# A change to a kernel

A Trainium2 kernel in raw Bass. Each change is traced through the code before it is run; then its result is given, and at the end why.

## The inputs

From the reference program:

~~~python
kernel_name = 'mk_seq_preln_d1_jaxref_r8_8eff33'
~~~

The reference program's inputs, by name, type and shape:

~~~text
L0_attn_x: float32 [8, 256, 128]
L0_attn_Wq: float32 [128, 128]
L0_attn_bq: float32 [128]
L0_attn_Wk: float32 [128, 128]
L0_attn_bk: float32 [128]
L0_attn_Wv: float32 [128, 128]
L0_attn_bv: float32 [128]
L0_attn_Wo: float32 [128, 128]
L0_attn_bo: float32 [128]
L0_ffn_w_router: float32 [128, 8]
L0_ffn_w1: float32 [8, 128, 512]
L0_ffn_b1: float32 [8, 512]
L0_ffn_w2: float32 [8, 512, 128]
L0_ffn_b2: float32 [8, 128]
~~~

## The kernel

This version passes the check below. Parts that the changes do not touch are left out, as marked.

~~~python
import concourse.bass as bass
from concourse import mybir
from contextlib import ExitStack
BATCHES, T, D = 8, 256, 128
HEADS, HD = 16, 8
TILES = T // 128
TOKENS = BATCHES * T
EXPERTS, HIDDEN, TOPK = 8, 512, 2
CAPACITY = int(1.5 * 4 * 256 * TOPK / EXPERTS)
SLOT_TILES = CAPACITY // 128
CHUNKS = HIDDEN // 128
SLOTS = EXPERTS * CAPACITY
ROW = D + 2
NOWHERE = 1 << 20
EPS = 1e-5
HALF = HEADS // 2
PART_ROWS = 96
SCORE_ROWS = PART_ROWS + 2
W_Q, W_K, W_QS, W_KS, W_V, W_O, W_R = 0, 128, 256, 384, 512, 640, 768
W_BIAS = W_R + EXPERTS
W_BV = W_BIAS + 4
W_COLS = W_BV + 1
C_ID, C_COS, C_SIN, C_UP, C_IOTA = 0, 128, 128 + T, 128 + 2 * T, 256 + 2 * T
C_TOK = C_IOTA + TILES * TOPK * EXPERTS
C_COLS = C_TOK + TILES
V_STEP = 265
V_BASE = [V_STEP * i - 9 * (i % 2) for i in range(4)]
V_COLS = 4 * V_STEP
FIRST, LAST = 1, 4
LOGITS, POS = 256, 320
XT_H = 1
SEAM = 8
DVE_LINKS, POOL_LINKS = 28, 6
class Count:
    def __init__(self, per_round):
        self.value, self.offset, self.per_round = 0, 0, per_round
    def in_loop(self):
        return not isinstance(self.offset, int)
    def next(self):
        self.value += 1
        return self.value + self.offset
def build(nc, x, wts, cst, bo, w1, b1, w2, b2, out, rows):
    fp32, fp32r, bf16 = mybir.dt.float32, mybir.dt.float32r, mybir.dt.bfloat16
    i32, u32 = mybir.dt.int32, mybir.dt.uint32
    ALU, ACT, AX = mybir.AluOpType, mybir.ActivationFunctionType, mybir.AxisListType
    ctx = ExitStack()
    with ctx:
        def sb(name, shape, dt=fp32):
            return ctx.enter_context(nc.sbuf_tensor(name, shape, dt))
        def sem(name):
            return ctx.enter_context(nc.semaphore(name))
        bank = [ctx.enter_context(nc.psum_tensor(f"bank{i}", [128, 512], fp32)) for i in range(8)]
        score_ps, max_ps, pv_ps = bank[0:2], bank[2:4], bank[4]
        psA, psB, psC = bank[5], bank[6], bank[7]
        W = sb("W", [128, W_COLS])
        C = sb("C", [128, C_COLS])
# ... lines 57 to 60 left out
        before = sb("before", [128, 128], bf16)
        every = sb("every", [128, 128], bf16)
        minus_half = sb("minus_half", [128, TILES])
        blank = sb("blank", [128, SLOTS // 256, ROW])
        ident = C[:, C_ID:C_ID + 128]
        def logits(t):
            return psC[:, LOGITS + EXPERTS * t:LOGITS + EXPERTS * t + EXPERTS]
# ... lines 68 to 77 left out
        QK = [sb(f"QK{p}", [SCORE_ROWS, HEADS, 2, T], fp32r) for p in range(2)]
        VA = sb("VA", [128, 2, V_COLS])
        negmax = sb("negmax", [128, 2, TILES, HALF])
        mparts = sb("mparts", [128, 2, TILES, 2, HALF], fp32r)
        mT = sb("mT", [2 * HALF, 2, T], fp32r)
        P = sb("P", [128, 8, 2 * T])
        O = sb("O", [128, 2, T])
        rsum = sb("rsum", [128, TILES * 8, 2])
        On = sb("On", [128, TILES, D])
        OT = sb("OT", [128, T])
        xres = sb("xres", [128, TILES, D])
        xbias = sb("xbias", [128, TILES, D])
        x1 = sb("x1", [128, TILES, D])
        stats2 = sb("stats2", [128, TILES, 6])
        mv2 = sb("mv2", [128, TILES, 2])
        rstd2 = sb("rstd2", [128, TILES])
        pay = sb("pay", [128, 2, TOPK, TILES, ROW])
        xn2T = sb("xn2T", [128, T])
        best = sb("best", [128, TILES, 8])
        besti = sb("besti", [128, TILES, 8], u32)
        choice = sb("choice", [128, TILES, TOPK])
        gap = sb("gap", [128, TILES])
        e2 = sb("e2", [128, TILES])
        den = sb("den", [128, TILES])
        onehot = sb("onehot", [128, TILES, TOPK, EXPERTS])
        chosen = sb("chosen", [128, TILES, EXPERTS], bf16)
        seen = sb("seen", [128, TILES + 1, EXPERTS], bf16)
        hit = sb("hit", [128, TILES, TOPK, EXPERTS])
        slot = sb("slot", [128, TILES, TOPK])
        over = sb("over", [128, TILES, TOPK])
        base = sb("base", [128, TILES, TOPK])
        dest = sb("dest", [128, 2, TILES, TOPK], i32)
        tok = sb("tok", [128, TILES])
        w1s = sb("w1s", [128, 2, HIDDEN])
# ... lines 112 to 125 left out
        stats1_ok, xn1_ok = sem("stats1_ok"), sem("xn1_ok")
        xT_ps, xT_ok, qk_ps, qs_ps, qk_ev, qs_ev = (sem(n) for n in ("xT_ps", "xT_ok", "qk_ps", "qs_ps", "qk_ev", "qs_ev"))
        v_ps, v_ok, rope_ok, hi_ok, parts_ok = (sem(n) for n in ("v_ps", "v_ok", "rope_ok", "hi_ok", "parts_ok"))
        moved = [sem("moved0"), sem("moved1")]
        max_ps_ok, max_ok, mparts_ok, mT_ps, mT_ok = (sem(n) for n in ("max_ps_ok", "max_ok", "mparts_ok", "mT_ps", "mT_ok"))
        max_in = [sem("max_in0"), sem("max_in1")]
        score_ok, prob_ok, pv_ok, O_ok = sem("score_ok"), sem("prob_ok"), sem("pv_ok"), sem("O_ok")
        Otr_ok, On_ok, OT_ps, OT_ok, y_ok = (sem(n) for n in ("Otr_ok", "On_ok", "OT_ps", "OT_ok", "y_ok"))
        xbias_ok, x1_ok, rstd1_ok, rstd2_ok, xn2_ok = (
            sem(n) for n in ("xbias_ok", "x1_ok", "rstd1_ok", "rstd2_ok", "xn2_ok"))
        tail_dma = sem("tail_dma")
        xn2T_ps, xn2T_ok, logit_ok, gap_ok, e2_ok, chosen_ok = (
            sem(n) for n in ("xn2T_ps", "xn2T_ok", "logit_ok", "gap_ok", "e2_ok", "chosen_ok"))
        pos_ok, slot_ok, pay_ok, rows2_ok = (sem(n) for n in ("pos_ok", "slot_ok", "pay_ok", "rows2_ok"))
        sent = [sem("sent0"), sem("sent1")]
        w_in, xe_in = [sem(f"w_in{n}") for n in range(2)], [sem(f"xe_in{n}") for n in range(4)]
        xeT_ps, xeT_ok, h_ps, hA_ok, hV_ok, ye_ps, yb_ok, yg_ok, added = (
            sem(n) for n in ("xeT_ps", "xeT_ok", "h_ps", "hA_ok", "hV_ok", "ye_ps", "yb_ok", "yg_ok", "added"))
        dve_chain, pool_chain = sem("dve_chain"), sem("pool_chain")
        dve_passed, pool_passed = sem("dve_passed"), sem("pool_passed")
        def steps(engine, late, early, count=None):
            rounds = (LAST - FIRST + 1) // 2
            for s in range(-4, FIRST):
                late(s, s)
                early(s + 1, s + 1)
            before_loop = count.value if count else 0
            with engine.Fori(0, rounds) as i:
                round_of[0] = i
                if count:
                    count.offset = i * count.per_round
                for j in range(2):
                    late(FIRST + 2 * i + j, FIRST + j)
                    early(FIRST + 2 * i + j + 1, FIRST + j + 1)
            round_of[0] = 0
            if count:
                assert count.value - before_loop == count.per_round, count.value - before_loop
                count.offset, count.value = 0, before_loop + rounds * count.per_round
            for s in range(LAST + 1, BATCHES + 1):
                late(s, s)
                early(s + 1, s + 1)
        def by_heads(heads):
            return (lambda s, k: heads(s, k, range(SEAM, HEADS))), (lambda s, k: heads(s, k, range(SEAM)))
        def live(like, b):
            return 0 <= like + b < BATCHES
        round_of = [0]
        def pair(s, k, b):
            return (k + b) // 2 + 1 + round_of[0]
        def atleast(engine, semaphore, value, like):
            assert like or isinstance(round_of[0], int)
            if like > 0:
                engine.wait_ge(semaphore, value)
        def apart(engine, passed):
            if not isinstance(round_of[0], int):
                engine.sem_inc(passed, 1)
        free_from_start = {"pe": (Otr_ok, OT_ps), "dve": (x1_ok, slot_ok), "pool": (xbias_ok, pay_ok)}
        block = ctx.enter_context(nc.Block())
        @block.sync
        def _(sp):
            def x_rows(b):
                return x[bass.ds(b * T, T), :].rearrange("(t p) d -> p t d", p=128)
            sp.dma_start(xin[:, 0], x_rows(0)).then_inc(x_in[0], 16)
# ... lines 187 to 192 left out
            def load_expert(e, j):
                sp.dma_start(w1s[:, j], w1[bass.ds(e * D, D), :]).then_inc(w_in[j], 16)
                sp.dma_start(w2s[:, j], w2[bass.ds(e * HIDDEN, HIDDEN), :].rearrange("(c p) d -> p c d", p=128)
                             ).then_inc(w_in[j], 16)
                sp.dma_start(b1s[:, j], b1[bass.ds(e * 128, 128), :]).then_inc(w_in[j], 16)
                sp.dma_start(b2s[:, j], b2[bass.ds(e, 1), :].rearrange("a d -> (a d)").partition_broadcast(128)
                             ).then_inc(w_in[j], 16)
            def moves(s, k):
                def move(half, b, kb):
                    p = kb % 2
                    if isinstance(b, int) and b < 2:
                        sp.wait_ge(zero_ok[p], half + 1)
                    atleast(sp, score_ok, (b - 2) * HEADS + (half + 1) * HALF, kb - 1)
                    sp.wait_ge(parts_ok, b + 1)
                    a, z = 64 * half, 64 * half + 64
                    for n, (lo, st) in enumerate([(0, 2), (0, 3), (1, 1)]):
                        sp.dma_start(QK[p][n * HD:(n + 1) * HD, half * HALF:(half + 1) * HALF].bitcast(fp32),
                                     parts[a:z, p, lo:lo + st + 1:st, :].bitcast(fp32)).then_inc(moved[half], 16)
                def move_max(half, b, kb):
                    p = kb % 2
                    sp.wait_ge(mT_ok, 2 * b + half + 1)
                    sp.dma_start(QK[p][PART_ROWS:SCORE_ROWS, half * HALF:(half + 1) * HALF, 0].bitcast(fp32),
                                 mT[:, half].bitcast(fp32)).then_inc(max_in[half], 16)
                return move, move_max
            def early(s, k):
                move, move_max = moves(s, k)
                if live(k, -1):
                    sp.wait_ge(xbias_ok, s)
                    sp.dma_start(xres[:], x_rows(s - 1)).then_inc(tail_dma, 16)
                if live(k, 1):
                    move(1, s + 1, k + 1)
                if live(k, 0):
                    move_max(1, s, k)
            def late(s, k):
                move, move_max = moves(s, k)
                if 1 <= k + 3 < BATCHES:
                    atleast(sp, xn1_ok, s + 2, k + 2)
                    sp.dma_start(xin[:, (k + 3) % 2], x_rows(s + 3)).then_inc(x_in[(k + 3) % 2], 16)
                if live(k, 2):
                    move(0, s + 2, k + 2)
                if live(k, 1):
                    move_max(0, s + 1, k + 1)
                if live(k, -1):
                    sp.wait_ge(x1_ok, s + 1)
                    sp.dma_start(out[bass.ds((s - 1) * T, T), :].rearrange("(t p) d -> p t d", p=128),
                                 x1[:]).then_inc(tail_dma, 16)
                if k == BATCHES - 2:
                    for e in range(2):
                        load_expert(e, e)
            steps(sp, late, early)
            for parity in range(2):
                sp.wait_ge(sent[parity], 16 + 16 * TILES * TOPK * BATCHES // 2)
            def load_rows(e, p):
                sp.dma_start(xe[:, p], rows[bass.ds(e * CAPACITY, CAPACITY), :].rearrange("(t p) r -> p t r", p=128)
                             ).then_inc(xe_in[p], 16)
            for e in range(4):
                load_rows(e, e)
            def refill(e):
                sp.wait_ge(ye_ps, e + 1)
                sp.wait_ge(yb_ok, e + 1)
                load_expert(e + 2, e % 2)
            for e in range(EXPERTS - 2):
                refill(e)
                if e < EXPERTS - 4:
                    sp.wait_ge(added, 16 * SLOT_TILES * (e + 1))
                    load_rows(e + 4, e)
            sp.wait_ge(added, 16 * SLOT_TILES * EXPERTS)
        @block.tensor
        def _(pe):
# ... lines 262 to 265 left out
            pe.wait_ge(bv_ok, 1)
            mm(psC[:, 0:D], bv_rep[:], W[:, W_O:W_O + D], start=True, stop=True).then_inc(bias_ps, 1)
            pe.wait_ge(cst_in, 16)
            def heads(s, k, run):
                p = k % 2
                def x_transpose():
                    pe.wait_ge(xn1_ok, s + 3)
                    atleast(pe, mT_ok, 2 * s + 1, k + 1)
                    for t in range(TILES):
                        i = tr(psB[:, 128 * t:128 * t + 128], xn1[:, p, t], ident)
                    i.then_inc(xT_ps, 1)
                def project(ps, cols, wait_bank, done):
                    pe.wait_ge(xT_ok, s + 3)
                    wait_bank()
                    for n, c in enumerate(cols):
                        i = mm(ps[:, T * n:T * n + T], W[:, c:c + 128], xT[:, p], start=True, stop=True)
                    i.then_inc(done, 1)
                def project_v():
                    if live(k, 2):
                        pe.wait_ge(qk_ev, s + 3)
                    for t in range(TILES):
                        i = mm(psB[:, 128 * t:128 * t + 128], xT[:, 1 - p, 128 * t:128 * t + 128],
                               W[:, W_V:W_V + 128], start=True, stop=True)
                    i.then_inc(v_ps, 1)
                def max_transpose(half, b, kb, ps):
                    pe.wait_ge(mparts_ok, 2 * b + half + 1)
                    for t in range(TILES):
                        i = tr(ps[0:2 * HALF, 128 * t:128 * t + 128],
                               mparts[:, half, t].rearrange("p a h -> p (a h)").bitcast(fp32), ident)
                    i.then_inc(mT_ps, 1)
                def max_scores(h):
                    g = (s + 1) * HEADS + h
                    if h % HALF == 0:
                        pe.wait_ge(moved[h // HALF], 48 * (s + 2))
                    atleast(pe, max_ok, g - 1, (k + 1) * HEADS + h - 1)
                    for t in range(TILES):
                        i = mm(max_ps[h % 2][:, T * t:T * t + T], QK[1 - p][0:PART_ROWS, h, 0, 128 * t:128 * t + 128],
                               QK[1 - p][0:PART_ROWS, h, 1, :], start=True, stop=True)
                    i.then_inc(max_ps_ok, 1)
                def scores(h):
                    g = s * HEADS + h
                    if h % HALF == 0:
                        pe.wait_ge(max_in[h // HALF], 16 * (s + 1))
                    atleast(pe, prob_ok, g - 1, k * HEADS + h - 1)
                    for t in range(TILES):
                        i = mm(score_ps[h % 2][:, T * t:T * t + T], QK[p][0:SCORE_ROWS, h, 1, 128 * t:128 * t + 128],
                               QK[p][0:SCORE_ROWS, h, 0, :], start=True, stop=True)
                    i.then_inc(score_ok, 1)
                def values(b, kb, n):
                    grp, pos = n // 2, n % 2
                    pe.wait_ge(prob_ok, b * HEADS + 4 * n + 4)
                    if n == 0:
                        pe.wait_ge(v_ok, b + 1)
# ... lines 319 to 327 left out
                def o_transpose():
                    pe.wait_ge(O_ok, s)
                    pe.wait_ge(slot_ok, s)
                    for t in range(TILES):
                        for g in range(2):
                            i = tr(psC[:, 256 * t + 128 * g:256 * t + 128 * g + 128],
                                   O[:, g, 128 * t:128 * t + 128], ident)
                    i.then_inc(Otr_ok, 1)
                def on_transpose():
                    pe.wait_ge(On_ok, s)
                    for t in range(TILES):
                        i = tr(psC[:, 128 * t:128 * t + 128], On[:, t], ident)
                    i.then_inc(OT_ps, 1)
                def project_out():
                    pe.wait_ge(OT_ok, s)
                    for t in range(TILES):
                        i = mm(psC[:, 128 * t:128 * t + 128], OT[:, 128 * t:128 * t + 128], W[:, W_O:W_O + D],
                               start=True, stop=True)
                    i.then_inc(y_ok, 1)
                def xn2_transpose():
                    pe.wait_ge(xn2_ok, s - 1)
                    for t in range(TILES):
                        i = tr(psC[:, 128 * t:128 * t + 128], pay[:, p, 0, t, 0:D], ident)
                    i.then_inc(xn2T_ps, 1)
                def router():
                    pe.wait_ge(xn2T_ok, s - 1)
                    for t in range(TILES):
                        i = mm(logits(t), xn2T[:, 128 * t:128 * t + 128], W[:, W_R:W_R + EXPERTS], start=True, stop=True)
                    i.then_inc(logit_ok, 1)
                def positions():
                    pe.wait_ge(chosen_ok, s - 1)
                    mm(psC[:, POS:POS + TILES * EXPERTS], before[:], chosen[:].rearrange("p t e -> p (t e)"),
                       start=True, stop=False)
                    mm(psC[:, POS:POS + TILES * EXPERTS], every[:], seen[:, 0:TILES].rearrange("p t e -> p (t e)"),
                       start=False, stop=True).then_inc(pos_ok, 1)
                for h in run:
                    if live(k, 0):
                        scores(h)
                    if live(k, 1):
                        max_scores(h)
                    if k == 0 and h == 0:
# ... lines 369 to 404 left out
            steps(pe, *by_heads(heads))
            pe.wait_ge(prob_ok, BATCHES * HEADS)
            pe.wait_ge(max_ok, BATCHES * HEADS)
            pe.wait_ge(mT_ok, 2 * BATCHES)
            pe.wait_ge(O_ok, BATCHES)
            def gather(e, r, q):
                pe.wait_ge(xe_in[q], 16 * (r + 1))
                pe.wait_ge(xeT_ok, e)
                for t in range(SLOT_TILES):
                    last = tr(bank[4][:, 128 * t:128 * t + 128], xe[:, q, t, 0:D], ident)
                last.then_inc(xeT_ps, 1)
            def expert(e, r, q, after):
                j = q % 2
                pe.wait_ge(w_in[j], 64 * (2 * r + q // 2 + 1))
                pe.wait_ge(xeT_ok, e + 1)
                for c in range(CHUNKS):
                    mm(bank[c][:, 0:CAPACITY], w1s[:, j, 128 * c:128 * c + 128], xeT[:, j], start=True, stop=True
                       ).then_inc(h_ps, 1)
                if after:
                    gather(e + 1, r + (q + 1) // 4, (q + 1) % 4)
                pe.wait_ge(yb_ok, e)
                for t in range(SLOT_TILES):
                    for c in range(CHUNKS):
                        if t == 0:
                            pe.wait_ge(hV_ok if c % 2 else hA_ok, 2 * e + c // 2 + 1)
                        last = mm(bank[5][:, 128 * t:128 * t + 128], hT[:, c, 128 * t:128 * t + 128],
                                  w2s[:, j, c], start=(c == 0), stop=(c == CHUNKS - 1))
                last.then_inc(ye_ps, 1)
            gather(0, 0, 0)
            for r in range(EXPERTS // 4):
                for q in range(4):
                    expert(4 * r + q, r, q, 4 * r + q < EXPERTS - 1)
        @block.scalar
        def _(act):
            fn = nc.scalar.activation
            act.wait_ge(wts_in, 16)
            act.wait_ge(va_set, 1)
            def heads(s, k, run):
                p = k % 2
                def probs(h):
                    g = s * HEADS + h
                    act.wait_ge(score_ok, g + 1)
                    if h % 4 == 0:
                        atleast(act, pv_ok, 4 * s + h // 4 - 1, 4 * k + h // 4 - 1)
                    fn(P[:, h % 8], score_ps[h % 2][:], ACT.Exp, scale=float(HD) ** -0.5).then_inc(prob_ok, 1)
                def copy_max(half, b, ps):
                    act.wait_ge(mT_ps, 2 * b + half + 1)
                    atleast(act, max_in[half], 16 * b, k + 1 - half)
                    fn(mT[:, half], ps[0:2 * HALF, 0:T], ACT.Copy).then_inc(mT_ok, 1)
                def copy_x():
                    act.wait_ge(xT_ps, s + 3)
                    atleast(act, v_ps, s + 1, k + 1)
                    fn(xT[:, p], psB[:, 0:T], ACT.Copy).then_inc(xT_ok, 1)
                def copy_v():
                    act.wait_ge(v_ps, s + 2)
                    atleast(act, pv_ok, 4 * s, k)
                    v = VA[:, 1 - p].rearrange("p (i r) -> p i r", r=V_STEP)[:, :, 0:256]
                    fn(v.rearrange("p i (g c) -> p i g c", c=32)[:, :, :, 0:HD],
                       psB[:, 0:2 * 128].rearrange("p (i g c) -> p i g c", i=4, c=HD), ACT.Copy).then_inc(v_ok, 1)
                def copy_o():
                    act.wait_ge(pv_ok, 4 * s)
                    act.wait_ge(Otr_ok, s)
                    fn(O[:].rearrange("p g t -> p (g t)"), pv_ps[:], ACT.Copy).then_inc(O_ok, 1)
                def copy_on():
                    act.wait_ge(OT_ps, s + 1)
                    fn(OT[:], psC[:, 0:T], ACT.Copy).then_inc(OT_ok, 1)
                def copy_xn2():
                    act.wait_ge(xn2T_ps, s - 1)
                    fn(xn2T[:], psC[:, 0:T], ACT.Copy).then_inc(xn2T_ok, 1)
                def second_rows():
                    act.wait_ge(xn2_ok, s - 1)
                    fn(pay[:, p, 1, :, 0:D], pay[:, p, 0, :, 0:D], ACT.Copy).then_inc(rows2_ok, 1)
                def exp_gap():
                    act.wait_ge(gap_ok, s - 1)
                    fn(e2[:], gap[:], ACT.Exp).then_inc(e2_ok, 1)
                for h in run:
                    if live(k, 0):
                        probs(h)
                    if h == 1 and live(k, -1):
                        copy_o()
                    if h == XT_H + 1 and live(k, 2):
                        copy_x()
                    if h == 2 and live(k, 0):
                        copy_max(1, s, psA)
                    if h == 1 and live(k, -2):
                        copy_xn2()
                    if h == 3 and live(k, -2):
                        second_rows()
                    if h == 5 and live(k, -2):
                        exp_gap()
                    if h == 10 and live(k, -1):
                        copy_on()
                    if h == 9 and live(k, 1):
                        copy_v()
                    if h == 12 and live(k, 1):
                        copy_max(0, s + 1, psB)
            steps(act, *by_heads(heads))
            def expert(e, j):
                act.wait_ge(xeT_ps, e + 1)
                fn(xeT[:, j], bank[4][:, 0:CAPACITY], ACT.Copy).then_inc(xeT_ok, 1)
                for c in (0, 2):
                    act.wait_ge(h_ps, 4 * e + c + 1)
                    act.wait_ge(ye_ps, e)
                    fn(hT[:, c], bank[c][:, 0:CAPACITY], ACT.Relu, bias=b1s[:, j, c:c + 1]).then_inc(hA_ok, 1)
            for e in range(EXPERTS):
                expert(e, e % 2)
        @block.vector
        def _(dve):
            V = nc.vector
            count = Count(DVE_LINKS)
            def link(ins, alone=False):
                ins.then_inc(dve_chain, 1)
                dve.wait_ge(dve_chain, count.next())
                if alone:
                    apart(dve, dve_passed)
            for free in free_from_start["dve"]:
                dve.sem_inc(free, 1)
            V.memset(ones[:], 1.0).then_inc(ones_set, 1)
            V.memset(QK[1][0:PART_ROWS, 0:HALF].bitcast(fp32), 0.0).then_inc(zero_ok[1], 1)
            link(V.memset(VA[:], 0.0))
            for p in range(2):
# ... lines 526 to 530 left out
            def first_constants():
                dve.wait_ge(wts_in, 16)
                V.tensor_copy(bv_rep[:], W[:, W_BV:W_BV + 1].to_broadcast([128, 128])).then_inc(bv_ok, 1)
                V.memset(every[:], 1.0)
                V.tensor_copy(before[:], C[:, C_UP:C_UP + 128]).then_inc(before_ok, 1)
            def second_constants():
                dve.wait_ge(bias_ps, 1)
                dve.wait_ge(bo_in, 16)
                V.tensor_tensor(attn_bias[:], psC[:, 0:D], bo_all[:], ALU.add).then_inc(attn_bias_ok, 1)
            def heads(s, k, run):
                p = k % 2
                def reduce(h):
                    g = (s + 1) * HEADS + h
                    dve.wait_ge(max_ps_ok, g + 1)
                    V.tensor_reduce(negmax[:, h // HALF, :, h % HALF],
                                    max_ps[h % 2][:].rearrange("p (t k) -> p t k", t=TILES),
                                    axis=AX.X, op=ALU.max, negate=True).then_inc(max_ok, 1)
                def split_max(half):
                    dve.wait_ge(max_ok, (s + 1) * HEADS + (half + 1) * HALF)
                    atleast(dve, mT_ps, 2 * (s + 1) + half - 1, k + 1)
                    link(V.tensor_copy(mparts[:, half, :, 0], negmax[:, half]))
                    V.tensor_tensor(mparts[:, half, :, 1], negmax[:, half], mparts[:, half, :, 0].bitcast(fp32),
                                    ALU.subtract).then_inc(mparts_ok, 1)
                def norm1_stats():
                    b = (k + 3) % 2
                    dve.wait_ge(x_in[b], 16 * pair(s, k, 3))
                    atleast(dve, xn1_ok, s + 2, k + 2)
                    for t in range(TILES):
                        i = V.bn_stats(stats1[:, b, t], xin[:, b, t])
                    link(i, True)
                    for t in range(TILES):
                        i = V.bn_aggr(mv1[:, b, t], stats1[:, b, t])
                    i.then_inc(stats1_ok, 1)
                def norm1():
                    b = (k + 3) % 2
                    dve.wait_ge(rstd1_ok, s + 4)
                    atleast(dve, xT_ps, s + 2, k + 2)
                    for t in range(TILES):
                        i = V.tensor_scalar(xn1[:, b, t], xin[:, b, t], mv1[:, b, t, 0:1], rstd1[:, b, t:t + 1],
                                            ALU.subtract, ALU.mult)
                    i.then_inc(xn1_ok, 1)
                def norm2():
                    dve.wait_ge(rstd2_ok, s)
                    for t in range(TILES):
                        i = V.tensor_scalar(pay[:, 1 - p, 0, t, 0:D], x1[:, t], mv2[:, t, 0:1], rstd2[:, t:t + 1],
                                            ALU.subtract, ALU.mult)
                    i.then_inc(xn2_ok, 1)
                def rotate(ps, ready, first, table, into, done):
                    dve.wait_ge(ready, s + 3)
                    atleast(dve, rope_ok, s + 2, k + 2)
                    for n in range(2):
                        i = V.scalar_tensor_tensor(
                            out=into[:, n], in0=ps[:, T * n:T * n + T],
                            scalar=W[:, W_BIAS + first + n:W_BIAS + first + n + 1], in1=C[:, table:table + T],
                            op0=ALU.add, op1=ALU.mult)
                    i.then_inc(done, 1)
                def normalise():
                    dve.wait_ge(Otr_ok, s + 1)
                    o = psC[:].rearrange("p (a c) -> p a c", c=32)[:, :, 0:18].rearrange("p a (b r) -> p a b r", r=9)
                    link(V.reciprocal(rsum[:].unsqueeze(3), o[:, :, :, HD:HD + 1]))
                    dve.wait_ge(OT_ps, s)
                    V.tensor_tensor(On[:].rearrange("p t (a b d) -> p (t a) b d", b=2, d=HD), o[:, :, :, 0:HD],
                                    rsum[:].unsqueeze(3).to_broadcast([128, TILES * 8, 2, HD]), ALU.mult
                                    ).then_inc(On_ok, 1)
                def residual():
                    dve.wait_ge(y_ok, s)
                    dve.wait_ge(xbias_ok, s + 1)
                    dve.wait_ge(tail_dma, 16 * (2 * s - 1))
                    dve.wait_ge(pay_ok, s)
                    link(V.tensor_tensor(x1[:], psC[:, 0:T].rearrange("p (t d) -> p t d", t=TILES), xbias[:], ALU.add))
                    for t in range(TILES):
                        i = V.bn_stats(stats2[:, t], x1[:, t])
                    link(i, True)
                    for t in range(TILES):
                        i = V.bn_aggr(mv2[:, t], stats2[:, t])
                    i.then_inc(x1_ok, 1)
                def choose():
                    dve.wait_ge(logit_ok, s - 1)
                    apart(dve, dve_passed)
                    for t in range(TILES):
                        i = V.max(best[:, t], logits(t))
                    link(i, True)
                    for t in range(TILES):
                        i = V.max_index(besti[:, t], best[:, t], logits(t))
                    V.tensor_tensor(gap[:], best[:, :, 1], best[:, :, 0], ALU.subtract).then_inc(gap_ok, 1)
                    dve.wait_ge(gap_ok, s - 1)
                    link(V.tensor_copy(choice[:], besti[:, :, 0:TOPK]))
                    link(V.tensor_tensor(
                        onehot[:], choice[:].unsqueeze(3).to_broadcast([128, TILES, TOPK, EXPERTS]),
                        C[:, C_IOTA:C_IOTA + TILES * TOPK * EXPERTS].rearrange("p (t k e) -> p t k e", t=TILES, k=TOPK),
                        ALU.is_equal))
                    link(V.tensor_tensor(chosen[:], onehot[:, :, 0], onehot[:, :, 1], ALU.add))
                    link(V.tensor_tensor(seen[:, 1], seen[:, 0], chosen[:, 0], ALU.add))
                    V.tensor_tensor(seen[:, 2], seen[:, 1], chosen[:, 1], ALU.add).then_inc(chosen_ok, 1)
                def place():
                    dve.wait_ge(pos_ok, s - 1)
                    dve.wait_ge(e2_ok, s - 1)
                    dve.wait_ge(pay_ok, s)
                    for t in range(TILES):
                        i = V.tensor_tensor(
                            hit[:, t], onehot[:, t],
                            psC[:, POS + EXPERTS * t:POS + EXPERTS * t + EXPERTS].unsqueeze(1).to_broadcast(
                                [128, TOPK, EXPERTS]), ALU.mult)
                    link(i)
                    V.tensor_reduce(slot[:], hit[:], axis=AX.X, op=ALU.add)
                    V.tensor_copy(seen[:, 0], seen[:, 2])
                    link(V.tensor_scalar(den[:], e2[:], 1.0, None, ALU.add))
                    V.tensor_scalar(over[:], slot[:], float(CAPACITY), float(NOWHERE), ALU.is_ge, ALU.mult)
                    V.scalar_tensor_tensor(out=base[:], in0=choice[:], scalar=float(CAPACITY), in1=slot[:],
                                           op0=ALU.mult, op1=ALU.add)
                    link(V.reciprocal(pay[:, p, 0, :, D:D + 1], den[:].unsqueeze(2)))
                    V.tensor_tensor(dest[:, p], base[:], over[:], ALU.add)
                    V.tensor_tensor(pay[:, p, 1, :, D], pay[:, p, 0, :, D], e2[:], ALU.mult).then_inc(slot_ok, 1)
                for h in run:
                    if live(k, 1):
                        reduce(h)
                        if h % HALF == HALF - 1:
                            split_max(h // HALF)
                    if h == 2 and live(k, -2):
                        choose()
                    if h == XT_H + 2 and live(k, 2):
                        rotate(psB, qk_ps, 0, C_COS, rot1, qk_ev)
                    if h == XT_H + 3 and live(k, 2):
                        rotate(psA, qs_ps, 2, C_SIN, rot2, qs_ev)
# ... lines 655 to 658 left out
                    if h == 9 and live(k, 3):
# ... lines 660 to 662 left out
                        if k == -2:
                            second_constants()
                            V.memset(QK[1][0:PART_ROWS, HALF:HEADS].bitcast(fp32), 0.0).then_inc(zero_ok[1], 1)
                    if h == 11 and live(k, 3):
                        norm1()
                    if h == 12 and live(k, -1):
                        residual()
                    if h == 14 and live(k, -1):
                        norm2()
            steps(dve, *by_heads(heads), count)
            def expert(e, j):
                for c in (1, 3):
                    dve.wait_ge(h_ps, 4 * e + c + 1)
                    dve.wait_ge(ye_ps, e)
                    V.tensor_scalar(hT[:, c], bank[c][:, 0:CAPACITY], b1s[:, j, c:c + 1], 0.0, ALU.add, ALU.max
                                    ).then_inc(hV_ok, 1)
                dve.wait_ge(ye_ps, e + 1)
                dve.wait_ge(yg_ok, e)
                V.tensor_tensor(yb[:], bank[5][:, 0:CAPACITY].rearrange("p (t d) -> p t d", d=D),
                                b2s[:, j].unsqueeze(1).to_broadcast([128, SLOT_TILES, D]), ALU.add
                                ).then_inc(yb_ok, 1)
# ... lines 684 to 686 left out
        def _(pool):
            G = nc.gpsimd
            count = Count(POOL_LINKS)
            def link(ins):
                ins.then_inc(pool_chain, 1)
                pool.wait_ge(pool_chain, count.next())
                apart(pool, pool_passed)
            for free in free_from_start["pool"]:
                pool.sem_inc(free, 1)
            G.memset(QK[0][0:PART_ROWS, 0:HALF].bitcast(fp32), 0.0).then_inc(zero_ok[0], 1)
            link(G.memset(minus_half[:], -0.5))
            def inverse_deviation(mv, rstd, done):
                link(G.tensor_scalar(rstd, mv[:, :, 1], 1.0, EPS, ALU.mult, ALU.add))
                G.tensor_tensor(rstd, rstd, minus_half[:], ALU.pow).then_inc(done, 1)
            def norm1(s, k):
                b = (k + 3) % 2
                pool.wait_ge(stats1_ok, s + 4)
                apart(pool, pool_passed)
                inverse_deviation(mv1[:, b], rstd1[:, b], rstd1_ok)
            def split_rope(s, k):
                p = k % 2
                pool.wait_ge(qk_ev, s + 3)
                pool.wait_ge(qs_ev, s + 3)
                G.tensor_tensor(rope[:], rot1[:], rot2[:], ALU.add).then_inc(rope_ok, 1)
                for half in range(2):
                    atleast(pool, moved[half], 48 * (s + 1), k + 1)
                pool.wait_ge(rope_ok, s + 3)
                apart(pool, pool_passed)
                G.tensor_scalar(parts[:, p, 0:4:2], rope[:], 1.0, 0.0, ALU.mult, ALU.add).then_inc(hi_ok, 1)
                pool.wait_ge(hi_ok, s + 3)
                G.tensor_tensor(parts[:, p, 1:4:2], rope[:], parts[:, p, 0:4:2].bitcast(fp32), ALU.subtract
                                ).then_inc(parts_ok, 1)
            def add_residual(s, k):
                pool.wait_ge(tail_dma, 16 * (2 * s - 1))
                pool.wait_ge(x1_ok, s)
                if k == 1:
                    pool.wait_ge(attn_bias_ok, 1)
                G.tensor_tensor(xbias[:], xres[:], attn_bias[:].unsqueeze(1).to_broadcast([128, TILES, D]), ALU.add
                                ).then_inc(xbias_ok, 1)
            def norm2(s, k):
                p = (k - 1) % 2
                pool.wait_ge(x1_ok, s + 1)
                pool.wait_ge(sent[p], 16 + 16 * TILES * TOPK * pair(s, k, -3))
                if k == 1:
                    pool.wait_ge(sent[1 - p], 16)
                apart(pool, pool_passed)
                inverse_deviation(mv2[:], rstd2[:], rstd2_ok)
                link(G.tensor_copy(pay[:, p, :, :, D + 1].bitcast(i32), tok[:].unsqueeze(1).to_broadcast(
                    [128, TOPK, TILES])))
                G.tensor_scalar(tok[:], tok[:], 1.0, float(T), ALU.mult, ALU.add).then_inc(pay_ok, 1)
            def dispatch(s, k, t):
                p = k % 2
                if t == 0:
                    pool.wait_ge(slot_ok, s)
                    pool.wait_ge(rows2_ok, s - 1)
                    apart(pool, pool_passed)
                for c in range(TOPK):
                    G.indirect_dma_start(
                        out=rows, out_offset=bass.IndirectOffsetOnAxis(ap=dest[:, p, t, c:c + 1], axis=0),
                        in_=pay[:, p, c, t], in_offset=None, bounds_check=SLOTS - 1, oob_is_err=False,
                    ).then_inc(sent[p], 16)
            def early(s, k):
                if live(k, -1):
                    add_residual(s, k)
                if live(k, 2):
                    split_rope(s, k)
                if live(k, -2):
                    dispatch(s, k, 0)
                    dispatch(s, k, 1)
            def late(s, k):
                if live(k, 3):
                    norm1(s, k)
                if live(k, -1):
                    norm2(s, k)
                if k == -3:
                    G.memset(QK[0][0:PART_ROWS, HALF:HEADS].bitcast(fp32), 0.0).then_inc(zero_ok[0], 1)
                    link(G.memset(blank[:], 0.0))
                    G.memset(blank[:, :, D + 1:D + 2].bitcast(i32), NOWHERE).then_inc(blank_set, 1)
                    pool.wait_ge(blank_set, 1)
                    for n in range(2):
                        G.dma_start(rows.rearrange("(n p r) d -> n p r d", n=2, p=128)[n],
                                    blank[:, 0:SLOTS // 256]).then_inc(sent[n], 16)
                    pool.wait_ge(cst_in, 16)
                    link(G.tensor_copy(tok[:], C[:, C_TOK:C_TOK + TILES]))
            steps(pool, late, early, count)
            pool.wait_ge(tail_dma, 16 * 2 * BATCHES)
            def expert(e, q):
                pool.wait_ge(yb_ok, e + 1)
                G.tensor_tensor(yg[:, q % 2], yb[:], xe[:, q, :, D:D + 1].to_broadcast([128, SLOT_TILES, D]), ALU.mult
                                ).then_inc(yg_ok, 1)
                pool.wait_ge(yg_ok, e + 1)
                atleast(pool, added, 16 * SLOT_TILES * e, e)
                for t in range(SLOT_TILES):
                    G.indirect_dma_start(
                        out=out, out_offset=bass.IndirectOffsetOnAxis(ap=xe[:, q, t, D + 1:D + 2].bitcast(i32), axis=0),
                        in_=yg[:, q % 2, t], in_offset=None, bounds_check=TOKENS - 1, oob_is_err=False,
                        compute_op=ALU.add).then_inc(added, 16)
            for e in range(EXPERTS):
                expert(e, e % 4)
def kernel(**inputs):
# ... lines 787 to 803 left out
    row_feature = np.tile(np.repeat(np.arange(HD), HALF), 2)
    part = np.arange(128)
    cst = np.concatenate([
        np.eye(128), cos.T[row_feature], sin.T[row_feature], part[:, None] < part[None, :],
        np.tile(np.arange(EXPERTS), (128, TILES * TOPK)), part[:, None] + 128 * np.arange(TILES)[None, :],
    ], axis=1).astype(np.float32)
# ... lines 810 to 817 left out
    args = {n: nc.dram_tensor(n, a.shape, mybir.dt.from_np(a.dtype), kind="ExternalInput").ap()
            for n, a in arrays.items()}
    out = nc.dram_tensor("out", (TOKENS, D), mybir.dt.float32, kind="ExternalOutput").ap()
    rows = nc.dram_tensor("rows", (SLOTS, ROW), mybir.dt.float32, kind="Internal").ap()
# ... lines 822 to 825 left out
~~~

## The check

Each version is built for the chip and then run in the instruction-level simulator with its race detector on. The run must end, and the outputs must be finite and agree with the reference within bounds. A version can fail by a data race, a semaphore race, a deadlock, NaN or inf, wrong values, a read of memory that it has not written, or a refusal by the build. The simulator fills memory that was never written with NaN and refuses most reads of bytes that still belong to an earlier tile. The race detector takes semaphore waits and drains, with what follows from them, as order. Queue order serves between TensorE's matmuls and transposes, except in the row-tile case below; on another engine it does not order a compute instruction's write after an earlier compute instruction's read, whatever the distance. It also counts as data races, when nothing orders them, two engines on one PSUM bank and 32-partition quadrant, reads included; two matmuls from different row tiles of one tiling mode into one bank and quadrant; and two Pool instructions in which different Q7 cores both read or both write the same 16 partitions, the cores being counted from each operand's start partition. A wait on an engine's compute instruction covers its earlier compute instructions. Most reads of SBUF or PSUM bytes last written under another tensor's name are refused, padding included.

## Change 1, to the kernel above

~~~diff
--- before.py
+++ after.py
@@ -30,7 +30,7 @@
 LOGITS, POS = 256, 320
 XT_H = 1
 SEAM = 8
-DVE_LINKS, POOL_LINKS = 28, 6
+DVE_LINKS, POOL_LINKS = 14, 10
 class Count:
     def __init__(self, per_round):
         self.value, self.offset, self.per_round = 0, 0, per_round
@@ -95,13 +95,12 @@
         xn2T = sb("xn2T", [128, T])
         best = sb("best", [128, TILES, 8])
         besti = sb("besti", [128, TILES, 8], u32)
-        choice = sb("choice", [128, TILES, TOPK])
         gap = sb("gap", [128, TILES])
         e2 = sb("e2", [128, TILES])
         den = sb("den", [128, TILES])
-        onehot = sb("onehot", [128, TILES, TOPK, EXPERTS])
-        chosen = sb("chosen", [128, TILES, EXPERTS], bf16)
-        seen = sb("seen", [128, TILES + 1, EXPERTS], bf16)
+        onehot = sb("onehot", [128, TILES, TOPK, EXPERTS], bf16)
+        chosen = sb("chosen", [128, EXPERTS])
+        seen = sb("seen", [128, EXPERTS], bf16)
         hit = sb("hit", [128, TILES, TOPK, EXPERTS])
         slot = sb("slot", [128, TILES, TOPK])
         over = sb("over", [128, TILES, TOPK])
@@ -131,8 +130,8 @@
         max_in = [sem("max_in0"), sem("max_in1")]
         score_ok, prob_ok, pv_ok, O_ok = sem("score_ok"), sem("prob_ok"), sem("pv_ok"), sem("O_ok")
         Otr_ok, On_ok, OT_ps, OT_ok, y_ok = (sem(n) for n in ("Otr_ok", "On_ok", "OT_ps", "OT_ok", "y_ok"))
-        xbias_ok, x1_ok, rstd1_ok, rstd2_ok, xn2_ok = (
-            sem(n) for n in ("xbias_ok", "x1_ok", "rstd1_ok", "rstd2_ok", "xn2_ok"))
+        xbias_ok, x1_ok, stats2_ok, rstd1_ok, rstd2_ok, xn2_ok = (
+            sem(n) for n in ("xbias_ok", "x1_ok", "stats2_ok", "rstd1_ok", "rstd2_ok", "xn2_ok"))
         tail_dma = sem("tail_dma")
         xn2T_ps, xn2T_ok, logit_ok, gap_ok, e2_ok, chosen_ok = (
             sem(n) for n in ("xn2T_ps", "xn2T_ok", "logit_ok", "gap_ok", "e2_ok", "chosen_ok"))
@@ -177,7 +176,7 @@
         def apart(engine, passed):
             if not isinstance(round_of[0], int):
                 engine.sem_inc(passed, 1)
-        free_from_start = {"pe": (Otr_ok, OT_ps), "dve": (x1_ok, slot_ok), "pool": (xbias_ok, pay_ok)}
+        free_from_start = {"pe": (Otr_ok, OT_ps), "act": (x1_ok,), "dve": (xn2_ok, slot_ok), "pool": (xbias_ok, pay_ok)}
         block = ctx.enter_context(nc.Block())
         @block.sync
         def _(sp):
@@ -340,12 +339,14 @@
                     i.then_inc(OT_ps, 1)
                 def project_out():
                     pe.wait_ge(OT_ok, s)
-                    for t in range(TILES):
-                        i = mm(psC[:, 128 * t:128 * t + 128], OT[:, 128 * t:128 * t + 128], W[:, W_O:W_O + D],
-                               start=True, stop=True)
+                    pe.wait_ge(xbias_ok, s + 1)
+                    for t in range(TILES):
+                        y = psC[:, 128 * t:128 * t + 128]
+                        mm(y, OT[:, 128 * t:128 * t + 128], W[:, W_O:W_O + D], start=True, stop=False)
+                        i = mm(y, ident, xbias[:, t], start=False, stop=True)
                     i.then_inc(y_ok, 1)
                 def xn2_transpose():
-                    pe.wait_ge(xn2_ok, s - 1)
+                    pe.wait_ge(xn2_ok, s)
                     for t in range(TILES):
                         i = tr(psC[:, 128 * t:128 * t + 128], pay[:, p, 0, t, 0:D], ident)
                     i.then_inc(xn2T_ps, 1)
@@ -356,10 +357,14 @@
                     i.then_inc(logit_ok, 1)
                 def positions():
                     pe.wait_ge(chosen_ok, s - 1)
-                    mm(psC[:, POS:POS + TILES * EXPERTS], before[:], chosen[:].rearrange("p t e -> p (t e)"),
-                       start=True, stop=False)
-                    mm(psC[:, POS:POS + TILES * EXPERTS], every[:], seen[:, 0:TILES].rearrange("p t e -> p (t e)"),
-                       start=False, stop=True).then_inc(pos_ok, 1)
+                    for t in range(TILES):
+                        at = psC[:, POS + EXPERTS * t:POS + EXPERTS * t + EXPERTS]
+                        i = mm(at, every[:], seen[:], start=True, stop=False)
+                        for c in range(TOPK):
+                            for u in range(t):
+                                mm(at, every[:], onehot[:, u, c], start=False, stop=False)
+                            i = mm(at, before[:], onehot[:, t, c], start=False, stop=(c == TOPK - 1))
+                    i.then_inc(pos_ok, 1)
                 for h in run:
                     if live(k, 0):
                         scores(h)
@@ -437,6 +442,8 @@
         @block.scalar
         def _(act):
             fn = nc.scalar.activation
+            for free in free_from_start["act"]:
+                act.sem_inc(free, 1)
             act.wait_ge(wts_in, 16)
             act.wait_ge(va_set, 1)
             def heads(s, k, run):
@@ -471,8 +478,13 @@
                 def copy_xn2():
                     act.wait_ge(xn2T_ps, s - 1)
                     fn(xn2T[:], psC[:, 0:T], ACT.Copy).then_inc(xn2T_ok, 1)
+                def copy_x1():
+                    act.wait_ge(y_ok, s)
+                    act.wait_ge(xn2_ok, s)
+                    act.wait_ge(tail_dma, 16 * (2 * s - 1))
+                    fn(x1[:].rearrange("p t d -> p (t d)"), psC[:, 0:T], ACT.Copy).then_inc(x1_ok, 1)
                 def second_rows():
-                    act.wait_ge(xn2_ok, s - 1)
+                    act.wait_ge(xn2_ok, s)
                     fn(pay[:, p, 1, :, 0:D], pay[:, p, 0, :, 0:D], ACT.Copy).then_inc(rows2_ok, 1)
                 def exp_gap():
                     act.wait_ge(gap_ok, s - 1)
@@ -498,6 +510,8 @@
                         copy_v()
                     if h == 12 and live(k, 1):
                         copy_max(0, s + 1, psB)
+                    if h == 12 and live(k, -1):
+                        copy_x1()
             steps(act, *by_heads(heads))
             def expert(e, j):
                 act.wait_ge(xeT_ps, e + 1)
@@ -542,15 +556,11 @@
                 def reduce(h):
                     g = (s + 1) * HEADS + h
                     dve.wait_ge(max_ps_ok, g + 1)
+                    if h % HALF == 0:
+                        atleast(dve, mparts_ok, 2 * (s + 1) + h // HALF - 1, k + 1)
                     V.tensor_reduce(negmax[:, h // HALF, :, h % HALF],
                                     max_ps[h % 2][:].rearrange("p (t k) -> p t k", t=TILES),
                                     axis=AX.X, op=ALU.max, negate=True).then_inc(max_ok, 1)
-                def split_max(half):
-                    dve.wait_ge(max_ok, (s + 1) * HEADS + (half + 1) * HALF)
-                    atleast(dve, mT_ps, 2 * (s + 1) + half - 1, k + 1)
-                    link(V.tensor_copy(mparts[:, half, :, 0], negmax[:, half]))
-                    V.tensor_tensor(mparts[:, half, :, 1], negmax[:, half], mparts[:, half, :, 0].bitcast(fp32),
-                                    ALU.subtract).then_inc(mparts_ok, 1)
                 def norm1_stats():
                     b = (k + 3) % 2
                     dve.wait_ge(x_in[b], 16 * pair(s, k, 3))
@@ -571,6 +581,7 @@
                     i.then_inc(xn1_ok, 1)
                 def norm2():
                     dve.wait_ge(rstd2_ok, s)
+                    dve.wait_ge(x1_ok, s + 1)
                     for t in range(TILES):
                         i = V.tensor_scalar(pay[:, 1 - p, 0, t, 0:D], x1[:, t], mv2[:, t, 0:1], rstd2[:, t:t + 1],
                                             ALU.subtract, ALU.mult)
@@ -592,18 +603,15 @@
                     V.tensor_tensor(On[:].rearrange("p t (a b d) -> p (t a) b d", b=2, d=HD), o[:, :, :, 0:HD],
                                     rsum[:].unsqueeze(3).to_broadcast([128, TILES * 8, 2, HD]), ALU.mult
                                     ).then_inc(On_ok, 1)
-                def residual():
+                def norm2_stats():
                     dve.wait_ge(y_ok, s)
-                    dve.wait_ge(xbias_ok, s + 1)
-                    dve.wait_ge(tail_dma, 16 * (2 * s - 1))
                     dve.wait_ge(pay_ok, s)
-                    link(V.tensor_tensor(x1[:], psC[:, 0:T].rearrange("p (t d) -> p t d", t=TILES), xbias[:], ALU.add))
-                    for t in range(TILES):
-                        i = V.bn_stats(stats2[:, t], x1[:, t])
+                    for t in range(TILES):
+                        i = V.bn_stats(stats2[:, t], psC[:, D * t:D * t + D])
                     link(i, True)
                     for t in range(TILES):
                         i = V.bn_aggr(mv2[:, t], stats2[:, t])
-                    i.then_inc(x1_ok, 1)
+                    i.then_inc(stats2_ok, 1)
                 def choose():
                     dve.wait_ge(logit_ok, s - 1)
                     apart(dve, dve_passed)
@@ -614,14 +622,10 @@
                         i = V.max_index(besti[:, t], best[:, t], logits(t))
                     V.tensor_tensor(gap[:], best[:, :, 1], best[:, :, 0], ALU.subtract).then_inc(gap_ok, 1)
                     dve.wait_ge(gap_ok, s - 1)
-                    link(V.tensor_copy(choice[:], besti[:, :, 0:TOPK]))
-                    link(V.tensor_tensor(
-                        onehot[:], choice[:].unsqueeze(3).to_broadcast([128, TILES, TOPK, EXPERTS]),
+                    V.tensor_tensor(
+                        onehot[:], besti[:, :, 0:TOPK].unsqueeze(3).to_broadcast([128, TILES, TOPK, EXPERTS]),
                         C[:, C_IOTA:C_IOTA + TILES * TOPK * EXPERTS].rearrange("p (t k e) -> p t k e", t=TILES, k=TOPK),
-                        ALU.is_equal))
-                    link(V.tensor_tensor(chosen[:], onehot[:, :, 0], onehot[:, :, 1], ALU.add))
-                    link(V.tensor_tensor(seen[:, 1], seen[:, 0], chosen[:, 0], ALU.add))
-                    V.tensor_tensor(seen[:, 2], seen[:, 1], chosen[:, 1], ALU.add).then_inc(chosen_ok, 1)
+                        ALU.is_equal).then_inc(chosen_ok, 1)
                 def place():
                     dve.wait_ge(pos_ok, s - 1)
                     dve.wait_ge(e2_ok, s - 1)
@@ -633,19 +637,18 @@
                                 [128, TOPK, EXPERTS]), ALU.mult)
                     link(i)
                     V.tensor_reduce(slot[:], hit[:], axis=AX.X, op=ALU.add)
-                    V.tensor_copy(seen[:, 0], seen[:, 2])
+                    V.tensor_reduce(chosen[:], onehot[:].rearrange("p t k e -> p e (t k)"), axis=AX.X, op=ALU.add)
                     link(V.tensor_scalar(den[:], e2[:], 1.0, None, ALU.add))
                     V.tensor_scalar(over[:], slot[:], float(CAPACITY), float(NOWHERE), ALU.is_ge, ALU.mult)
-                    V.scalar_tensor_tensor(out=base[:], in0=choice[:], scalar=float(CAPACITY), in1=slot[:],
+                    V.scalar_tensor_tensor(out=base[:], in0=besti[:, :, 0:TOPK], scalar=float(CAPACITY), in1=slot[:],
                                            op0=ALU.mult, op1=ALU.add)
                     link(V.reciprocal(pay[:, p, 0, :, D:D + 1], den[:].unsqueeze(2)))
                     V.tensor_tensor(dest[:, p], base[:], over[:], ALU.add)
+                    V.tensor_tensor(seen[:], seen[:], chosen[:], ALU.add)
                     V.tensor_tensor(pay[:, p, 1, :, D], pay[:, p, 0, :, D], e2[:], ALU.mult).then_inc(slot_ok, 1)
                 for h in run:
                     if live(k, 1):
                         reduce(h)
-                        if h % HALF == HALF - 1:
-                            split_max(h // HALF)
                     if h == 2 and live(k, -2):
                         choose()
                     if h == XT_H + 2 and live(k, 2):
@@ -666,7 +669,7 @@
                     if h == 11 and live(k, 3):
                         norm1()
                     if h == 12 and live(k, -1):
-                        residual()
+                        norm2_stats()
                     if h == 14 and live(k, -1):
                         norm2()
             steps(dve, *by_heads(heads), count)
@@ -718,14 +721,14 @@
                                 ).then_inc(parts_ok, 1)
             def add_residual(s, k):
                 pool.wait_ge(tail_dma, 16 * (2 * s - 1))
-                pool.wait_ge(x1_ok, s)
+                atleast(pool, y_ok, s - 1, k - 1)
                 if k == 1:
                     pool.wait_ge(attn_bias_ok, 1)
                 G.tensor_tensor(xbias[:], xres[:], attn_bias[:].unsqueeze(1).to_broadcast([128, TILES, D]), ALU.add
                                 ).then_inc(xbias_ok, 1)
             def norm2(s, k):
                 p = (k - 1) % 2
-                pool.wait_ge(x1_ok, s + 1)
+                pool.wait_ge(stats2_ok, s)
                 pool.wait_ge(sent[p], 16 + 16 * TILES * TOPK * pair(s, k, -3))
                 if k == 1:
                     pool.wait_ge(sent[1 - p], 16)
@@ -745,7 +748,16 @@
                         out=rows, out_offset=bass.IndirectOffsetOnAxis(ap=dest[:, p, t, c:c + 1], axis=0),
                         in_=pay[:, p, c, t], in_offset=None, bounds_check=SLOTS - 1, oob_is_err=False,
                     ).then_inc(sent[p], 16)
+            def split_max(s, k, half):
+                pool.wait_ge(max_ok, (s + 1) * HEADS + (half + 1) * HALF)
+                atleast(pool, mT_ps, 2 * (s + 1) + half - 1, k + 1)
+                apart(pool, pool_passed)
+                link(G.tensor_scalar(mparts[:, half, :, 0], negmax[:, half], 1.0, 0.0, ALU.mult, ALU.add))
+                G.tensor_tensor(mparts[:, half, :, 1], negmax[:, half], mparts[:, half, :, 0].bitcast(fp32),
+                                ALU.subtract).then_inc(mparts_ok, 1)
             def early(s, k):
+                if live(k, 0):
+                    split_max(s - 1, k - 1, 1)
                 if live(k, -1):
                     add_residual(s, k)
                 if live(k, 2):
@@ -754,6 +766,8 @@
                     dispatch(s, k, 0)
                     dispatch(s, k, 1)
             def late(s, k):
+                if live(k, 1):
+                    split_max(s, k, 0)
                 if live(k, 3):
                     norm1(s, k)
                 if live(k, -1):
~~~

### Trace

1. Hunks in order.
- Constants: DVE_LINKS 28 to 14, POOL_LINKS 6 to 10.
- Buffers: `choice` goes. `onehot` becomes bf16, `chosen` fp32 `[128, EXPERTS]`, `seen` bf16 `[128, EXPERTS]`.
- Semaphores: `stats2_ok` is new. `x1_ok` is freed by ACT, `xn2_ok` by DVE.
- PE `project_out`: waits for `xbias_ok`, and adds xbias by an identity matmul into psC (bank 7).
- PE `xn2_transpose`: waits for xn2_ok at s. `positions`: accumulates per t from `seen` and `onehot`.
- ACT: `copy_x1` at h == 12 copies psC to x1. `second_rows` waits at s.
- DVE: `split_max` goes. `reduce` waits for mparts_ok, and `norm2` for x1_ok.
- DVE: `residual` becomes `norm2_stats`, reading psC. `choose` and `place` are rewritten.
- Pool: `add_residual` waits for y_ok, `norm2` for stats2_ok. `split_max` is added in early and late.

2. Do the link counts match the assertion? DVE per step: norm1_stats 1, normalise 1, norm2_stats 1, choose 1, place 3, which is 7, so 14 per round. The old count was 2+1+1+2+5+3 = 14 per step, 28 per round. Pool: the norm1 deviation 1, norm2 2, two split_max calls 2, which is 5, so 10 per round. Both constants agree.

3. Does `split_max` on Pool keep its indices? In late(-1), half 0 of batch 0 waits for max_ok >= 8. Early(0) calls `split_max(-1, -1, 1)` and waits for max_ok >= 16; PE issued heads 8..15 in late(-1). At middle trip s = 2, late waits for max_ok >= 56 and mT_ps >= 5. Early(3) handles batch 3 half 1 with max_ok >= 64 and mT_ps >= 6, which is the transpose of batch 2's half 1. The last is early(7), for batch 7, max_ok >= 128. The low part reads the high part after a `link`. Pool touches only SBUF here, and the operands start at partition 0.

4. Can `reduce` overwrite negmax while Pool reads it? For batch 1, h = 0 waits for mparts_ok >= 1 and h = 8 for >= 2. These are batch 0's splits of halves 0 and 1. `atleast(dve, mparts_ok, 2 * (s + 1) + h // HALF - 1, k + 1)` closes this.

5. Does the xbias handshake hang? At s = 1, xbias_ok has 1 from the start and early(1) brings it to 2. Late(1) `project_out` waits for 2. Early(2) `add_residual` waits for y_ok >= 1, so the PE read of batch 0's xbias is finished. At s = 8, add_residual waits for y_ok >= 7, and project_out then waits for xbias_ok >= 9. The chain advances. In `project_out`, each t starts its group and finishes it before the next t starts; clearing the bank's written bits for t = 1 does not disturb t = 0's completed data.

6. Is x1 safe? `copy_x1` at s = 1 waits for xn2_ok >= 1 (the free count); at s = 2 for >= 2, given by norm2(1). `act.wait_ge(tail_dma, 16 * (2 * s - 1))` at s = 2 asks for 48: load 1, store 1, load 2. SP issues load 3 only after store 2's wait for x1_ok >= 3, so it cannot fill in. DVE `norm2` reads x1 after `dve.wait_ge(x1_ok, s + 1)`. The store uses the same value.

7. Is mv2 or stats2 overwritten early? pay_ok >= s means that Pool passed norm2(s-1), which had waited for stats2_ok. The DVE link between bn_stats and bn_aggr covers norm2(s-1)'s reads of mv2. rstd2 is rewritten after stats2_ok >= s, and that wait covers the earlier DVE norm2. These are ordered.

8. Who accesses psC after y_ok? At s = 1, PE raises y_ok to 1. ACT waits and runs `fn(x1[:].rearrange("p t d -> p (t d)"), psC[:, 0:T], ACT.Copy)`. DVE waits for the same y_ok and runs `V.bn_stats(stats2[:, t], psC[:, D * t:D * t + D])`. Both read bank 7 across all 128 partitions, hence all four quadrants. The question is whether another wait puts one before the other.

9. ACT's waits: y_ok >= 1, xn2_ok >= 1 (met at start), tail_dma >= 16 (the xres load). None follows from bn_stats at s = 1. `copy_max(0, s + 1, psB)` ahead of it on ACT needs mT_ps >= 5. That needs Pool's half-0 split of batch 2, which needs reductions through h = 7, all before norm2_stats. Pool's late order is split_max, norm1, norm2, so the split does not need stats2_ok.

10. DVE's waits: y_ok >= 1 and pay_ok >= 1, the latter met at start. `reduce(12)` ahead of it needs max_ps_ok for head 12. PE's matmul there needs earlier max_ok, and scores(12) needs prob_ok through head 10 only. Neither needs copy_x1. `dve.wait_ge(x1_ok, s + 1)` stands in norm2, after the statistics. So nothing orders ACT's read against DVE's in either direction. Later s only ask for the previous batch's norm2 in both.

11. Does the read-only nature excuse it? The Trainium skill's PSUM page says that ScalarE and VectorE reading one bank and quadrant together raise PSUM_COLLISION, reads against reads included. The check counts that pair as a race too. The old residual had a single reader of psC at this point; the split into two readers brought no order between them.

12. Remaining places. The next writer of psC, `xn2_transpose`, waits for xn2_ok >= s in early(s), so DVE norm2(s-1) and through it ACT's copy are done. In `choose`, onehot follows max_index by the gap_ok wait. In `positions`, t = 0 sums seen and both choices, and t = 1 adds tile 0's choices; pos_ok precedes the rewriting of seen. `chosen` is read after two links. The counts are small integers, exact in bf16, and chosen is fp32. The initial memset of seen lies in left-out lines and stays unjudged. xbias as a moving operand and psC as an input of bn_stats are legal memories for TensorE and VectorE.

13. The counts close and no cycle or illegal operand is visible. The forecast is a data race: unordered reads of bank 7 by ACT `copy_x1` and DVE `norm2_stats`, first at s = 1 and again for every batch. The missing order does not depend on the schedule. A fault around the hidden initialisation of seen is only possible, and would be met later, in `positions`.

Verdict before the run: it fails with a data race (chance of passing: 4 in 100).

### Result

The version failed with a data race.

~~~text
PsumBankConflict: PSUM bank conflict (core 0): Activation READ(bank7) and the earlier DVE READ(bank7) both use PSUM bank 7, partitions 0-31, and nothing orders them: the earlier instruction is DVE instruction #112 and engine Activation is only synchronized with DVE instructions through #101.
Prior Instruction I-2630 : DVE BNStats out=[dt.float32@stats2_set+6:[[12, 128], [1, 6]]] in=[dt.float32@bank7_set+128:[[512, 128], [1, 128]]]  update:S[dve_chain]++1
Current Instruction I-1962 : ACT Activation wait:S[tail_dma]>=R[Activation_tmp_1959] out=[dt.float32@x1_set:[[256, 128], [1, 256]]] in=[dt.float32@bank7_set:[[512, 128], [1, 256]], 0, 1, 0] func=ActivationFunctionType.Copy  update:S[x1_ok]++1
~~~

## Trying a fix

Step 8 names the pair, steps 9 and 10 the missing order: Activation I-1962 is `copy_x1`, DVE I-2630 (#112) the `bn_stats` of `norm2_stats`, both on bank 7. Activation knows DVE only through #101. The copy should wait for `stats2_ok`, which follows the statistics and implies `y_ok`.

~~~diff
--- before.py
+++ after.py
@@ -480,5 +480,5 @@
                     fn(xn2T[:], psC[:, 0:T], ACT.Copy).then_inc(xn2T_ok, 1)
                 def copy_x1():
-                    act.wait_ge(y_ok, s)
+                    act.wait_ge(stats2_ok, s)
                     act.wait_ge(xn2_ok, s)
                     act.wait_ge(tail_dma, 16 * (2 * s - 1))
~~~

`stats2_ok` comes from the last `bn_aggr`, which follows both `bn_stats` reads, so the copy comes after them; PE's write is covered through DVE's own `y_ok` wait. `norm2_stats` does not wait for x1, and its `pay_ok` comes from the previous batch, so no cycle closes. The number of waits on ACT is unchanged. Remaining risk: the left-out initialisation of `seen`, and semaphore order around Pool's new `split_max`. Chance of passing: 84 in 100.

The patched version passed the check.

The run confirms the order: with `copy_x1` waiting for `stats2_ok`, the check passes (the patched version was not run on a chip). The patch cures the fault, as the copy now follows both statistics reads. It gives up any overlap of the copy with `norm2_stats`; the rest of the change stays. The code printed shows no other place to mend. The forecast's risks, one of them in the left-out initialisation of `seen`, did not show.

## Why change 1 failed

The deciding rule is that two engines on one PSUM bank and quadrant need an order between them, reads included. It stands in the check's text and on the Trainium skill's PSUM page. A semaphore that releases both readers supplies no such order.

Before the change, `residual` on DVE was the one reader of the projected result, and its sum went to `x1` in SBUF, from which the statistics were taken. ACT had no access to bank 7 at that point.

A chip would be exposed too: overlapping ACT and DVE reads raise `PSUM_COLLISION` and mostly return wrong data. Whether these two overlap in time was not run.

The trace in hindsight. Steps 8 to 10 decided it and hold: both readers are released by `y_ok`, and the other waits of `copy_x1` and `norm2_stats` were tested in both directions. Step 11 supplied the rule that reads also conflict.

Recounting gives 7 DVE links a step (14 a round) and 5 Pool links (10 a round), as step 2 has it. The calls of `normalise`, `place` and `norm1_stats` are in left-out lines, so that count assumes one of each. Step 10 does not show where PE issues `project_out`, but the missing order does not depend on it.

The doubt about the first write of `seen` is settled for the checker: the patched version leaves those lines unchanged and passes. The link counts and the `xbias` and `split_max` handshakes also stand unchanged in it.

To carry over. When a change lets a second engine access a PSUM bank and quadrant that another engine also accesses, check that waits, directly or through others, put one access before the other. This holds for two reads and for different columns too, and a common producer semaphore alone gives no such order.
